# A change to a kernel

A Trainium2 kernel in raw Bass. Each change is traced through the code before it is run; then its result is given, and at the end why.

## The inputs

The reference program's inputs, by name, type and shape:

~~~text
x: float32 [1250, 512]
src: int32 [20000]
dst: int32 [20000]
edge_attr_512: float32 [20000, 512]
L0_gnn_Wq: float32 [512, 512]
L0_gnn_bq: float32 [512]
L0_gnn_Wr: float32 [512, 1536]
L0_gnn_br: float32 [512]
L0_gnn_Wk: float32 [512, 512]
L0_gnn_bk: float32 [512]
L0_gnn_Wv: float32 [512, 512]
L0_gnn_bv: float32 [512]
L0_gnn_Wo: float32 [512, 512]
L0_gnn_bo: float32 [512]
L0_gnn_gamma: float32 [512]
L0_gnn_beta: float32 [512]
L0_mix_w_qkv: float32 [512, 1536]
L0_mix_w_proj: float32 [512, 512]
L0_mix_b_proj: float32 [512]
L0_ffn_w_up: float32 [256, 512]
L0_ffn_w_down: float32 [512, 256]
~~~

## The kernel

This version passes the check below. Parts that the changes do not touch are left out, as marked.

~~~python
import numpy as np
import concourse.bass as bass
# ... lines 3 to 8 stand in the diff
ACT = mybir.ActivationFunctionType
AX = mybir.AxisListType
P = 128
N, D, E, H = 1250, 512, 20000, 8
DH = D // H
C = D // P
NT = -(-N // P)
NP = NT * P
NLAST = N - (NT - 1) * P
ET = -(-E // P)
ELAST = E - (ET - 1) * P
HW = DH + 1
ROW = H * HW
TROW = ROW + H
QROW = D + H
# ... lines 24 to 33 left out
def bc(ap, n):
    return ap.unsqueeze(len(ap.shape)).to_broadcast(list(ap.shape) + [n])
def layer(nc, x, src, dst, ef, Wq, bq, Wr, br, Wk, bk, Wv, bv, Wo, bo, gamma, beta,
          w_qkv, w_proj, b_proj, w_up, w_down, out):
    q_table = nc.dram_tensor("q_table", [NP, QROW], F32, kind="Internal").ap()
    kv_table = nc.dram_tensor("kv_table", [NP, 2 * D], F32, kind="Internal").ap()
    merge = [nc.dram_tensor(f"merge{i}", [NP, TROW], F32, kind="Internal").ap() for i in range(2)]
    top = ExitStack()
    with top:
        def keep(name, shape, dt=F32):
            return top.enter_context(nc.sbuf_tensor(name, shape, dt))
        ident = keep("ident", [P, P])
        xnT = keep("xnT", [P, C, NP])
# ... lines 47 to 53 stand in the diff
                return mid.enter_context(nc.sbuf_tensor(name, shape, dt))
# ... lines 55 to 67 stand in the diff
        def sem(name):
            return ctx.enter_context(nc.semaphore(name))
        raw = sb("raw", [P, C, D])
        raw2 = sb("raw2", [P, C, D])
        wr = sb("wr", [P, C, 3 * D])
        WkT = sb("WkT", [P, C, D])
        WvT = sb("WvT", [P, C, D])
        br_col = sb("br_col", [P, C])
        bkv = sb("bkv", [1, 2 * D])
        stats = sb("stats", [P, NT, 6])
# ... lines 78 to 84 stand in the diff
        ident_step, ones_set = sem("ident_step"), sem("ones_set")
# ... lines 86 to 92 stand in the diff
        @block.sync
        def _(sp):
            sp.wait_ge(x_clear, 1)
            sp.dma_start(res[:, 0:NT - 1, :], x[0:(NT - 1) * P, :].rearrange("(t p) d -> p t d", p=P)).then_inc(x_in, 16)
            sp.dma_start(res[0:NLAST, NT - 1, :], x[(NT - 1) * P:N, :]).then_inc(x_in, 16)
            for i, (w, _) in enumerate(weights):
# ... lines 99 to 102 left out
        def _(pool):
            pool.memset(ident[:, :], 0.0).then_inc(ident_step, 1)
            pool.memset(ones[:, :], 1.0).then_inc(ones_set, 1)
            pool.wait_ge(ident_step, 1)
            pool.affine_select(out=ident[:, :], in_=ident[:, :], compare_op=ALU.not_equal, fill=1.0, base=0,
                               pattern=[[-1, P]], channel_multiplier=1).then_inc(ident_step, 1)
        @block.vector
        def _(dve):
            dve.memset(res[:, NT - 1, :], 0.0).then_inc(x_clear, 1)
            dve.wait_ge(x_in, 32)
            for t in range(NT):
                dve.bn_stats(stats[:, t, :], res[:, t, :]).then_inc(stats_done, 1)
# ... lines 115 to 118 left out
            dve.tensor_scalar(std[:, :], mv[:, :, 1], LN_EPS, None, ALU.add).then_inc(var_eps, 1)
            dve.wait_ge(std_done, 1)
            dve.reciprocal(rstd[:, :], std[:, :]).then_inc(rstd_done, 1)
            dve.wait_ge(rstd_done, 1)
            for t in range(NT):
                if t >= 2:
# ... lines 125 to 130 stand in the diff
                dve.tensor_tensor(kv_bias[0:1, half * D:(half + 1) * D], banks[half][0:1, :],
                                  bkv[0:1, half * D:(half + 1) * D], ALU.add).then_inc(fold_copied, 1)
        @block.scalar
        def _(act):
            act.dma_start(wr[:, :, :], Wr.rearrange("(c p) i -> p c i", p=P)).then_inc(wr_in, 16)
            act.dma_start(br_col[:, :], br.rearrange("(c p) -> p c", p=P),
                              allow_slow_non_contiguous=True).then_inc(small_in, 16)
            act.dma_start(bkv[:, 0:D], bk.unsqueeze(0)).then_inc(small_in, 16)
            act.dma_start(bkv[:, D:2 * D], bv.unsqueeze(0)).then_inc(small_in, 16)
            act.wait_ge(var_eps, 1)
            act.activation(std[:, :], std[:, :], ACT.Sqrt).then_inc(std_done, 1)
            for k in range(4 * C + NT):
                act.wait_ge(turned, k + 1)
                bank = banks[k % 8][:, :].rearrange("p (c o) -> p c o", c=C)
                if k < 4 * C:
                    to = weights[k // C][1][:, :, (k % C) * P:(k % C + 1) * P]
                else:
                    to = xnT[:, :, (k - 4 * C) * P:(k - 4 * C + 1) * P]
                act.activation(to, bank, ACT.Copy).then_inc(copied, 1)
# ... lines 150 to 158 stand in the diff
            for k in range(4 * C + NT):
                if k >= 8:
                    pe.wait_ge(copied, k - 7)
                if k < 4 * C:
                    pe.wait_ge(w_in[k // C], 16)
                    source = raws[(k // C) % 2][:, k % C, :]
                else:
                    pe.wait_ge(xn_done, k - 4 * C + 1)
                    source = xn[:, (k - 4 * C) % 2, :]
                for c in range(C):
                    last = pe.transpose(banks[k % 8][:, c * P:(c + 1) * P], source[:, c * P:(c + 1) * P], ident[:, :])
# ... lines 170 to 172 left out
            for k in range(24):
                part, ic, half = k // 8, k // 2 % C, k % 2
                if k >= 8:
                    pe.wait_ge(fold_copied, k - 7)
                for rc in range(C):
                    last = pe.matmul(banks[k % 8][:, :], wr[:, rc, part * D + ic * P:part * D + (ic + 1) * P],
                                     (WkT, WvT)[half][:, rc, :], start=rc == 0, stop=rc == C - 1)
                last.then_inc(folded, 1)
            pe.wait_ge(small_in, 48)
            pe.wait_ge(fold_copied, 24)
            for half in range(2):
                for rc in range(C):
                    last = pe.matmul(banks[half][0:1, :], br_col[:, rc:rc + 1], (WkT, WvT)[half][:, rc, :],
                                     start=rc == 0, stop=rc == C - 1)
                last.then_inc(folded, 1)
def node_tables(nc, bq, q_table, kv_table, merge, xnT, ones, WqT, Mn, kv_bias, v2):
    with ExitStack() as ctx:
        def sb(name, shape, dt=F32):
            return ctx.enter_context(nc.sbuf_tensor(name, shape, dt))
        def sem(name):
            return ctx.enter_context(nc.semaphore(name))
# ... lines 194 to 197 left out
        empty = sb("empty", [P, TROW])
        banks = [ctx.enter_context(nc.psum_tensor(f"nbank{i}", [P, D], F32)) for i in range(5)]
        bq_in, done, empty_set, tables_out = sem("bq_in"), sem("done"), sem("empty_set"), sem("tables_out")
        q_copied, kv_copied, own_mul, own_sum, v2_copied = (
            sem("q_copied"), sem("kv_copied"), sem("own_mul"), sem("own_sum"), sem("v2_copied"))
        q_stored = [sem(f"q_stored{i}") for i in range(2)]
        kv_stored = [sem(f"kv_stored{i}") for i in range(2)]
        block = ctx.enter_context(nc.Block())
        @block.sync
        def _(sp):
            sp.dma_start(bq_row[:, :], bq.unsqueeze(0)).then_inc(bq_in, 16)
            for t in range(NT):
                sp.wait_ge(kv_copied, 2 * (t + 1))
                sp.dma_start(kv_table[t * P:(t + 1) * P, :], kv_out[:, t % 2, :]).then_inc(kv_stored[t % 2], 16)
                sp.wait_ge(own_sum, t + 1)
                sp.dma_start(q_table[t * P:(t + 1) * P, :], q_out[:, t % 2, :]).then_inc(q_stored[t % 2], 16)
# ... lines 214 to 217 left out
        def _(pool):
            pool.memset(empty[:, 0:ROW], 0.0).then_inc(empty_set, 1)
            pool.memset(empty[:, ROW:TROW], NEG).then_inc(empty_set, 1)
            pool.wait_ge(empty_set, 2)
            for i in range(2):
                for t in range(NT):
                    pool.dma_start(merge[i][t * P:(t + 1) * P, :], empty[:, :]).then_inc(tables_out, 16)
            pool.wait_ge(tables_out, 16 * 2 * NT)
        @block.tensor
        def _(pe):
            pe.wait_ge(bq_in, 16)
            for t in range(NT):
                for b in range(5):
# ... lines 231 to 239 left out
                    for c in range(C):
                        rhs = WqT[:, c, :] if b == 0 else Mn[:, (b - 1) // 2, c, ((b - 1) % 2) * D:((b - 1) % 2 + 1) * D]
# ... lines 242 to 248 left out
                    last.then_inc(done, 1)
        @block.scalar
        def _(act):
            for t in range(NT):
                act.wait_ge(done, 5 * t + 1)
                if t >= 2:
                    act.wait_ge(q_stored[t % 2], 16 * (t // 2))
                act.activation(q_out[:, t % 2, 0:D], banks[0][:, :], ACT.Copy).then_inc(q_copied, 1)
                if t >= 2:
                    act.wait_ge(kv_stored[t % 2], 16 * (t // 2))
                for half in range(2):
                    act.wait_ge(done, 5 * t + 2 + half)
                    act.activation(kv_out[:, t % 2, half * D:(half + 1) * D], banks[1 + half][:, :],
                                   ACT.Copy).then_inc(kv_copied, 1)
                act.wait_ge(done, 5 * t + 5)
                act.activation(v2[:, t, :], banks[4][:, :], ACT.Copy).then_inc(v2_copied, 1)
        @block.vector
        def _(dve):
            for t in range(NT):
                dve.wait_ge(done, 5 * t + 4)
# ... lines 269 to 271 left out
                dve.tensor_tensor(own[:, :], banks[3][:, :], q_out[:, t % 2, 0:D], ALU.mult).then_inc(own_mul, 1)
                dve.wait_ge(own_mul, t + 1)
                dve.tensor_reduce(q_out[:, t % 2, D:QROW], own[:, :].rearrange("p (h d) -> p h d", h=H),
                                  AX.X, ALU.add).then_inc(own_sum, 1)
def mix_branch(nc, w_qkv, w_proj, b_proj, xnT, ident, ones, res):
    with ExitStack() as ctx:
        def sb(name, shape, dt=F32):
            return ctx.enter_context(nc.sbuf_tensor(name, shape, dt))
        def sem(name):
            return ctx.enter_context(nc.semaphore(name))
# ... lines 282 to 297 left out
        w_in, wp_in = sem("w_in"), sem("wp_in")
        k_done, v_done, q_done = sem("k_done"), sem("v_done"), sem("q_done")
        low, exped, high = sem("low"), sem("exped"), sem("high")
        v_copied, v_ones, kv_added, kvd_zero, kvd_done = (
            sem("v_copied"), sem("v_ones"), sem("kv_added"), sem("kvd_zero"), sem("kvd_done"))
        y_done, z_eps, z_inv, y_scaled, y_turned, yT_copied, p_done, res_done = (
            sem("y_done"), sem("z_eps"), sem("z_inv"), sem("y_scaled"), sem("y_turned"), sem("yT_copied"),
            sem("p_done"), sem("res_done"))
# ... lines 306 to 308 left out
        def _(sp):
            sp.dma_start(w[:, :, :], w_qkv.rearrange("(c p) o -> p c o", p=P)).then_inc(w_in, 16)
            sp.dma_start(wp[:, :, :], w_proj.rearrange("(c p) o -> p c o", p=P)).then_inc(wp_in, 16)
            sp.dma_start(bp[:, :], b_proj.unsqueeze(0)).then_inc(wp_in, 16)
        @block.gpsimd
        def _(pool):
            pool.memset(v1[:, :, :, DH:HW], 1.0).then_inc(v_ones, 1)
            pool.memset(kvd[:, :, :], 0.0).then_inc(kvd_zero, 1)
        @block.vector
        def _(dve):
            for t in range(NT):
                dve.wait_ge(k_done, t + 1)
# ... lines 321 to 326 left out
                dve.scalar_tensor_tensor(kf[:, t % 2, :], kb[t % 2][:, :], 0.0, big[:, t % 2, :],
                                         ALU.max, ALU.add).then_inc(high, 1)
            for j, (c, n0, nn) in enumerate(QJ):
# ... lines 330 to 334 left out
                dve.scalar_tensor_tensor(qfT[:, c, n0:n0 + nn], kb[t % 2][:, 0:nn], 0.0, big[:, t % 2, 0:nn],
                                         ALU.max, ALU.add).then_inc(high, 1)
            dve.wait_ge(kv_added, NT)
            dve.wait_ge(kvd_zero, 1)
            for c in range(C):
                dve.tensor_copy(kvd[0:DH, c, 0:HW], kvb[c][0:DH, 0:HW]).then_inc(kvd_done, 1)
                dve.tensor_copy(kvd[DH:P, c, HW:PAIR], kvb[c][DH:P, HW:PAIR]).then_inc(kvd_done, 1)
            for t in range(NT):
# ... lines 343 to 345 left out
                for b in range(2):
                    heads = kb[b][:, 0:2 * PAIR].rearrange("p (h e) -> p h e", e=HW)
                    dve.tensor_scalar(z[:, 0, 4 * b:4 * b + 4], heads[:, :, DH], MIX_EPS, None,
                                      ALU.add).then_inc(z_eps, 1)
# ... lines 350 to 354 left out
                for b in range(2):
                    heads = kb[b][:, 0:2 * PAIR].rearrange("p (h e) -> p h e", e=HW)
                    dve.tensor_tensor(y[:, t % 2, b * 256:(b + 1) * 256].rearrange("p (h d) -> p h d", d=DH),
                                      heads[:, :, 0:DH], bc(z[:, 1, 4 * b:4 * b + 4], DH), ALU.mult).then_inc(y_scaled, 1)
                dve.wait_ge(p_done, t + 1)
                dve.tensor_tensor(res[:, t, :], vb[1][:, :], res[:, t, :], ALU.add).then_inc(res_done, 1)
        @block.scalar
        def _(act):
            for t in range(NT):
# ... lines 364 to 367 left out
                act.wait_ge(v_done, t + 1)
# ... lines 369 to 371 left out
                act.activation(v1[:, t % 2, :, 0:DH], vb[t % 2][:, :].rearrange("p (h d) -> p h d", h=H),
                               ACT.Copy).then_inc(v_copied, 1)
# ... lines 374 to 378 left out
            for t in range(NT):
# ... lines 380 to 382 left out
                act.activation(yT[:, t % 2, :], vb[0][:, :], ACT.Copy).then_inc(yT_copied, 1)
        @block.tensor
        def _(pe):
# ... lines 386 to 394 left out
            for t in range(NT):
                if t >= 2:
                    pe.wait_ge(high, t - 1)
                for c in range(C):
                    last = pe.matmul(kb[t % 2][:, :], xnT[:, c, t * P:(t + 1) * P], w[:, c, D:2 * D],
                                     start=c == 0, stop=c == C - 1)
                last.then_inc(k_done, 1)
                if t >= 2:
                    pe.wait_ge(v_copied, t - 1)
                for c in range(C):
                    last = pe.matmul(vb[t % 2][:, :], xnT[:, c, t * P:(t + 1) * P], w[:, c, 2 * D:3 * D],
                                     start=c == 0, stop=c == C - 1)
                last.then_inc(v_done, 1)
# ... lines 408 to 410 left out
            for j, (c, n0, nn) in enumerate(QJ):
                pe.wait_ge(high, NT + j - 1)
                for k in range(C):
                    last = pe.matmul(kb[(NT + j) % 2][:, 0:nn], w[:, k, c * P:(c + 1) * P], xnT[:, k, n0:n0 + nn],
# ... lines 415 to 420 left out
            for t in range(NT):
# ... lines 422 to 430 left out
                for c in range(C):
                    last = pe.transpose(vb[0][:, c * P:(c + 1) * P], y[:, t % 2, c * P:(c + 1) * P], ident[:, :])
                last.then_inc(y_turned, 1)
                pe.wait_ge(yT_copied, t + 1)
                if t >= 1:
                    pe.wait_ge(res_done, t)
# ... lines 437 to 443 stand in the diff
        def two(name, shape, dt=F32):
            return [sb(f"{name}{u}", shape, dt) for u in range(2)]
        def sem(name):
            return ctx.enter_context(nc.semaphore(name))
        ident16 = sb("ident16", [P, 4, P], BF16)
        pick = sb("pick", [3 * H, H, P], BF16)
# ... lines 450 to 459 stand in the diff
        count = sb("count", [P, 1])
        put_id = two("put_id", [P, 1], I32)
        kv = two("kv", [P, 2 * D])
        qc = two("qc", [P, QROW])
        old = two("old", [P, TROW])
        new = two("new", [P, TROW])
        score0 = sb("score_sum", [P, H])
        score = two("score", [P, H])
        rest = sb("rest", [P, 2, H])
# ... lines 469 to 476 stand in the diff
        psV = ctx.enter_context(nc.psum_tensor("psV", [P, D], F32))
        psB = ctx.enter_context(nc.psum_tensor("psB", [P, 2, D], F32))
        psS = ctx.enter_context(nc.psum_tensor("psS", [P, 2, D], F32))
        psA = ctx.enter_context(nc.psum_tensor("psA", [P, 2 * D], BF16))
        consts = sem("consts")
# ... lines 482 to 497 stand in the diff
        def over_tiles(eng, engine, body):
            body(0, 0, P)
            body(0, 1, P)
            with nc.Fori(1, J, engines=[engine]) as i:
                j = eng.snap(i)
                body(j, 0, P)
                body(j, 1, P)
            body(J, 0, ELAST)
        def later(j):
            return not (isinstance(j, int) and j == 0)
        def fixed(eng):
            eng.wait_ge(consts, 8)
        def value(eng, v):
            if not isinstance(v, int):
                v = eng.snap(v)
                eng.compute_val(v)
            return v
        @block.sync
        def _(sp):
            def load(j, u, r):
                t = 2 * j + u
                row, before_last, dmas = value(sp, t * P), value(sp, t - 1), value(sp, 16 * j)
                if later(j):
                    fixed(sp)
                    sp.wait_ge(putid_ready, before_last)
                    sp.wait_ge(kv_in[u], dmas)
                    sp.wait_ge(q_in[u], dmas)
                    sp.wait_ge(old_in[u], dmas)
                    sp.wait_ge(turned, before_last)
                sp.dma_start(src_id[u][0:r, :], src[bass.ds(row, r)].unsqueeze(1)).then_inc(ids_in[u], 16)
                sp.dma_start(dst_id[u][0:r, :], dst[bass.ds(row, r)].unsqueeze(1)).then_inc(ids_in[u], 16)
                sp.dma_start(dst_row[u][0:r, 0:r],
                             dst[bass.ds(row, r)].unsqueeze(0).to_broadcast([r, r])).then_inc(ids_in[u], 16)
                sp.dma_start(efs[u][0:r, :], ef[bass.ds(row, r), :]).then_inc(ef_in[u], 16)
            over_tiles(sp, mybir.EngineType.SP, load)
        @block.gpsimd
        def _(pool):
# ... lines 535 to 540 left out
            pool.affine_select(out=before[:, :], in_=before[:, :], compare_op=ALU.is_gt, fill=0.0, base=0,
                               pattern=[[-1, P]], channel_multiplier=1).then_inc(consts, 1)
            for part in range(3):
                pool.wait_ge(consts, 5 + part)
                pool.affine_select(out=pick[:, :, :], in_=pick[:, :, :], compare_op=ALU.not_equal, fill=1.0,
                                   base=-H * part, pattern=[[-1, H], [0, P]], channel_multiplier=1).then_inc(consts, 1)
# ... lines 547 to 567 stand in the diff
                    pool.wait_ge(v_added, before_last)
# ... lines 569 to 583 stand in the diff
        def _(act):
            def turn(j, u, r):
                t = 2 * j + u
# ... lines 587 to 605 stand in the diff
            with nc.Fori(1, J, engines=[mybir.EngineType.Activation]) as i:
                j = act.snap(i)
                turn(j, 0, P)
                rest_of(j - 1, 1, P)
                turn(j, 1, P)
                rest_of(j, 0, P)
            turn(J, 0, ELAST)
            rest_of(J - 1, 1, P)
            rest_of(J, 0, ELAST)
        @block.vector
        def _(dve):
# ... lines 617 to 626 stand in the diff
            def tile(j, u, r):
# ... lines 628 to 638 stand in the diff
                                  ALU.mult).then_inc(apart_ready, 1)
                dve.wait_ge(consts, 5)
                if not first:
                    dve.wait_ge(putid_ready, t)
                dve.tensor_tensor_reduce(out=junk[0:r, 0:r], in0=same[u][0:r, 0:r], in1=before[0:r, 0:r], scale=OOB,
                                         scalar=0.0, op0=ALU.mult, op1=ALU.add,
                                         accum_out=count[0:r, 0:1]).then_inc(counted, 1)
# ... lines 646 to 652 stand in the diff
                dve.wait_ge(k_added, t + 1)
                dve.wait_ge(q_in[u], 16 * (j + 1))
                dve.tensor_tensor(psK[0:r, :], psK[0:r, :], qc[u][0:r, 0:D], ALU.mult).then_inc(k_times_q, 1)
                dve.wait_ge(k_times_q, t + 1)
                dve.tensor_reduce(score0[0:r, :], psK[0:r, :].rearrange("p (h d) -> p h d", h=H), AX.X,
# ... lines 658 to 664 stand in the diff
                    dve.wait_ge(parts_turned, t)
                dve.tensor_copy(parts[0:r, 0:H], score[u][0:r, :]).then_inc(part_step, 1)
                dve.wait_ge(part_step, 4 * t + 1)
                dve.tensor_tensor(rest[0:r, 0, :], score[u][0:r, :], parts[0:r, 0:H], ALU.subtract).then_inc(part_step, 1)
                dve.wait_ge(part_step, 4 * t + 2)
                dve.tensor_copy(parts[0:r, H:2 * H], rest[0:r, 0, :]).then_inc(part_step, 1)
                dve.wait_ge(part_step, 4 * t + 3)
                dve.tensor_tensor(rest[0:r, 1, :], rest[0:r, 0, :], parts[0:r, H:2 * H], ALU.subtract).then_inc(part_step, 1)
                dve.wait_ge(part_step, 4 * t + 4)
                dve.tensor_copy(parts[0:r, 2 * H:3 * H], rest[0:r, 1, :]).then_inc(parts_ready, 1)
                dve.wait_ge(v_done, t + 1)
                dve.tensor_tensor(psV[0:r, :], psV[0:r, :], kv[u][0:r, D:2 * D], ALU.add).then_inc(v_added, 1)
                if not first:
                    merge_step(j if u == 1 else j - 1, 1 - u, P)
                dve.wait_ge(spread, t + 1)
                dve.tensor_reduce(top[u][0:r, :], psB[0:r, :, 0:4 * r].rearrange("p b (h e) -> p b h e", h=4), AX.X,
                                  ALU.max).then_inc(top_ready, 1)
# ... lines 682 to 699 stand in the diff
        def _(pe):
            def turn(j, u, r):
                t = 2 * j + u
                pe.wait_ge(ef_in[u], 16 * (j + 1))
                if not (isinstance(t, int) and t == 0):
                    pe.wait_ge(efT_ready, t)
                for c in range(C):
                    last = pe.transpose(psT[:, c * P:c * P + r], efs[u][0:r, c * P:(c + 1) * P], ident[0:r, 0:r])
# ... lines 708 to 714 stand in the diff
                for b in range(2):
# ... lines 716 to 737 stand in the diff
                pe.transpose(psA[0:3 * H, 0:r], parts[0:r, :], ident16[0:r, 0, 0:r]).then_inc(parts_turned, 1)
                if not first:
                    sum_step(j if u == 1 else j - 1, 1 - u, P)
                pe.wait_ge(partsT_ready, t + 1)
                pe.wait_ge(apart_ready, t + 1)
                if not first:
                    pe.wait_ge(top_ready, t)
# ... lines 745 to 755 left out
            with nc.Fori(1, J - 1, engines=[mybir.EngineType.PE]) as i:
                j = pe.snap(i)
                tile(j, 0, P, (j, 1, P))
                tile(j, 1, P, (j + 1, 0, P))
            tile(J - 1, 0, P, (J - 1, 1, P))
            tile(J - 1, 1, P, (J, 0, ELAST))
            tile(J, 0, ELAST, None)
            sum_step(J, 0, ELAST)
def gnn_end(nc, merge, bo, gamma, beta, ident, xnT, v2, WoT, res):
    with ExitStack() as ctx:
        def sb(name, shape, dt=F32):
            return ctx.enter_context(nc.sbuf_tensor(name, shape, dt))
        def sem(name):
            return ctx.enter_context(nc.semaphore(name))
        rows = sb("rows", [P, 2, 2, TROW])
# ... lines 771 to 773 left out
        part = sb("part", [P, 2, ROW])
        tot = sb("tot", [P, ROW])
# ... lines 776 to 780 left out
        col = sb("col", [P, 3, C])
# ... lines 782 to 784 left out
        banks = [ctx.enter_context(nc.psum_tensor(f"gbank{i}", [P, D], F32)) for i in range(4)]
        rows_in = [sem(f"rows_in{i}") for i in range(2)]
        col_in, step, dif_done, scl_done, g_done, g_turned, gT_done, o_done, oT_done, bn, sd_in, sd_out, norm, back, added = (
            sem(n) for n in ("col_in", "merge_link", "dif_done", "scl_done", "g_done", "g_turned", "gT_done", "o_done",
# ... lines 789 to 791 left out
        REAL = [(0, 512), (512, 512), (1024, N - 1024)]
        @block.sync
        def _(sp):
            for i, v in enumerate((bo, gamma, beta)):
                sp.dma_start(col[:, i, :], v.rearrange("(c p) -> p c", p=P),
                              allow_slow_non_contiguous=True).then_inc(col_in, 16)
            for t in range(NT):
                if t >= 2:
                    sp.wait_ge(g_done, t - 1)
                for i in range(2):
                    sp.dma_start(rows[:, t % 2, i, :], merge[i][t * P:(t + 1) * P, :]).then_inc(rows_in[t % 2], 16)
        @block.vector
        def _(dve):
# ... lines 805 to 809 left out
            for t in range(NT):
                a = rows[:, t % 2, :, :]
                dve.wait_ge(rows_in[t % 2], 32 * (t // 2 + 1))
                link(dve.tensor_tensor(nmax[:, :], a[:, 0, ROW:TROW], a[:, 1, ROW:TROW], ALU.max))
                for i in range(2):
                    last = dve.tensor_tensor(dif[:, i, :], a[:, i, ROW:TROW], nmax[:, :], ALU.subtract)
                    last.then_inc(dif_done, 1)
                dve.wait_ge(scl_done, t + 1)
                for i in range(2):
                    link(dve.tensor_tensor(part[:, i, :].rearrange("p (h e) -> p h e", e=HW),
# ... lines 820 to 833 left out
                dve.tensor_tensor(g[:, t % 2, :], g[:, t % 2, :], own[:, :], ALU.add).then_inc(g_done, 1)
                dve.wait_ge(g_done, t + 1)
            dve.wait_ge(col_in, 48)
            for j, (c, n0, nn) in enumerate(OJ):
                dve.wait_ge(o_done, j + 1)
                dve.scalar_tensor_tensor(oT[:, c, n0:n0 + nn], banks[j % 4][:, 0:nn], col[:, 0, c:c + 1],
                                         xnT[:, c, n0:n0 + nn], ALU.add, ALU.add).then_inc(oT_done, 1)
# ... lines 841 to 845 left out
            dve.tensor_scalar(sd[:, 0, :], mv[:, :, 1], LN_EPS, None, ALU.add).then_inc(sd_in, 1)
# ... lines 847 to 851 left out
            for c in range(C):
                dve.tensor_scalar(oT[:, c, :], oT[:, c, :], sd[:, 3, c:c + 1], sd[:, 2, c:c + 1], ALU.mult,
                                  ALU.add).then_inc(norm, 1)
            for t in range(NT):
                dve.wait_ge(back, t + 1)
                dve.tensor_tensor(res[:, t, :], banks[t % 4][:, :], res[:, t, :], ALU.add).then_inc(added, 1)
        @block.scalar
        def _(act):
            for t in range(NT):
                act.wait_ge(dif_done, 2 * (t + 1))
                act.activation(scl[:, :, :], dif[:, :, :], ACT.Exp, scale=SCALE).then_inc(scl_done, 1)
                act.wait_ge(g_turned, t + 1)
                act.activation(gT[:, :, t * P:(t + 1) * P], banks[t % 4][:, :].rearrange("p (c e) -> p c e", c=C),
                               ACT.Copy).then_inc(gT_done, 1)
# ... lines 866 to 891 left out
def ffn(nc, w_up, w_down, ident, res, out):
    with ExitStack() as ctx:
        def sb(name, shape, dt=F32):
            return ctx.enter_context(nc.sbuf_tensor(name, shape, dt))
        def sem(name):
            return ctx.enter_context(nc.semaphore(name))
# ... lines 898 to 905 left out
        sums = sb("sums", [P, 2])
# ... lines 907 to 911 left out
        xn = sb("fxn", [P, D])
# ... lines 913 to 925 left out
        py = [ctx.enter_context(nc.psum_tensor(f"py{i}", [P, D], F32)) for i in range(2)]
        w_in, cst, idb, step, total, sd_in, sd_out = (sem(n) for n in (
            "fw_in", "fcst", "fidb", "ffn_link", "w_total", "fsd_in", "fsd_out"))
        w_ready, w_turned, w_copied = sem("w_ready"), sem("fw_turned"), sem("fw_copied")
        x_ready, x_turned, xT_ready, h_done, h_ready, h_turned, hT_ready, y_done, y_ready = (sem(n) for n in (
            "fx_ready", "fx_turned", "fxT_ready", "fh_done", "fh_ready", "fh_turned", "fhT_ready", "fy_done", "fy_ready"))
        stored = [sem(f"stored{i}") for i in range(2)]
# ... lines 933 to 947 left out
        def _(dve):
# ... lines 949 to 953 left out
            dve.tensor_copy(ident_b[:, :], ident[:, :]).then_inc(idb, 1)
# ... lines 955 to 968 left out
            dve.tensor_scalar(sd[:, 0, :], mv[:, :, 1], LN_EPS, None, ALU.add).then_inc(sd_in, 1)
# ... lines 970 to 1113 left out
~~~

## The check

Each version is built for the chip and then run in the instruction-level simulator with its race detector on. The run must end, and the outputs must be finite and agree with the reference within bounds. A version can fail by a data race, a semaphore race, a deadlock, NaN or inf, wrong values, a read of memory that it has not written, or a refusal by the build. The simulator fills memory that was never written with NaN and refuses most reads of bytes that still belong to an earlier tile.

## Change 1, to the kernel above

~~~diff
--- before.py
+++ after.py
@@ -3,6 +3,7 @@
 from concourse import mybir
 from contextlib import ExitStack
 F32 = mybir.dt.float32
+F32R = mybir.dt.float32r
 BF16 = mybir.dt.bfloat16
 I32 = mybir.dt.int32
 ALU = mybir.AluOpType
@@ -47,7 +48,8 @@
         res = keep("res", [P, NT, D])
         v2 = keep("v2", [P, NT, D])
         WoT = keep("WoT", [P, C, D])
-        Me = keep("Me", [P, C, 2 * D])
+        Me_hi = keep("Me_hi", [P, C, 2 * D], F32R)
+        Me_lo = keep("Me_lo", [P, C, 2 * D], F32R)
         ones = keep("ones", [1, P])
         with ExitStack() as mid:
             def sb(name, shape, dt=F32):
@@ -55,13 +57,13 @@
             Mn = sb("Mn", [P, 2, C, 2 * D])
             WqT = sb("WqT", [P, C, D])
             kv_bias = sb("kv_bias", [1, 2 * D])
-            prepare(nc, x, Wq, bq, Wr, br, Wk, bk, Wv, bv, Wo, ident, ones, xnT, res, WqT, WoT, Me, Mn, kv_bias)
+            prepare(nc, x, Wq, bq, Wr, br, Wk, bk, Wv, bv, Wo, ident, ones, xnT, res, WqT, WoT, Me_hi, Me_lo, Mn, kv_bias, v2)
             node_tables(nc, bq, q_table, kv_table, merge, xnT, ones, WqT, Mn, kv_bias, v2)
         mix_branch(nc, w_qkv, w_proj, b_proj, xnT, ident, ones, res)
-        edges(nc, src, dst, ef, q_table, kv_table, merge, ident, Me)
+        edges(nc, src, dst, ef, q_table, kv_table, merge, ident, Me_hi, Me_lo)
         gnn_end(nc, merge, bo, gamma, beta, ident, xnT, v2, WoT, res)
         ffn(nc, w_up, w_down, ident, res, out)
-def prepare(nc, x, Wq, bq, Wr, br, Wk, bk, Wv, bv, Wo, ident, ones, xnT, res, WqT, WoT, Me, Mn, kv_bias):
+def prepare(nc, x, Wq, bq, Wr, br, Wk, bk, Wv, bv, Wo, ident, ones, xnT, res, WqT, WoT, Me_hi, Me_lo, Mn, kv_bias, v2):
     with ExitStack() as ctx:
         def sb(name, shape, dt=F32):
             return ctx.enter_context(nc.sbuf_tensor(name, shape, dt))
@@ -78,7 +80,7 @@
         mv = sb("mv", [P, NT, 2])
         std = sb("std", [P, NT])
         rstd = sb("rstd", [P, NT])
-        xn = sb("xn", [P, 2, D])
+        xn = v2[:, 0:2, :]
         banks = [ctx.enter_context(nc.psum_tensor(f"bank{i}", [P, D], F32)) for i in range(8)]
         x_clear, x_in, w_in = sem("x_clear"), sem("x_in"), [sem(f"w_in{i}") for i in range(4)]
         wr_in, small_in = sem("wr_in"), sem("small_in")
@@ -86,7 +88,7 @@
         stats_done, mv_done, var_eps, std_done, rstd_done, xn_done = (
             sem("stats_done"), sem("mv_done"), sem("var_eps"), sem("std_done"), sem("rstd_done"), sem("xn_done"))
         turned, copied = sem("turned"), sem("copied")
-        folded, fold_copied = sem("folded"), sem("fold_copied")
+        folded, fold_copied, hi_ready = sem("folded"), sem("fold_copied"), sem("hi_ready")
         block = ctx.enter_context(nc.Block())
         raws = [raw, raw2]
         weights = [(Wk, WkT), (Wv, WvT), (Wq, WqT), (Wo, WoT)]
@@ -125,6 +127,11 @@
                     dve.wait_ge(turned, 4 * C + t - 1)
                 dve.tensor_scalar(xn[:, t % 2, :], res[:, t, :], mv[:, t, 0:1], rstd[:, t:t + 1],
                                   ALU.subtract, ALU.mult).then_inc(xn_done, 1)
+            for k in range(16, 24):
+                ic, half = k // 2 % C, k % 2
+                dve.wait_ge(hi_ready, k - 15)
+                dve.tensor_tensor(Me_lo[:, ic, half * D:(half + 1) * D], banks[k % 8][:, :],
+                                  Me_hi[:, ic, half * D:(half + 1) * D].bitcast(F32), ALU.subtract).then_inc(fold_copied, 1)
             dve.wait_ge(small_in, 48)
             for half in range(2):
                 dve.wait_ge(folded, 24 + half + 1)
@@ -150,9 +157,11 @@
             for k in range(24):
                 act.wait_ge(folded, k + 1)
                 part, ic, half = k // 8, k // 2 % C, k % 2
-                to = (Me[:, ic, half * D:(half + 1) * D] if part == 2
-                      else Mn[:, part, ic, half * D:(half + 1) * D])
-                act.activation(to, banks[k % 8][:, :], ACT.Copy).then_inc(fold_copied, 1)
+                if part == 2:
+                    act.activation(Me_hi[:, ic, half * D:(half + 1) * D], banks[k % 8][:, :], ACT.Copy).then_inc(hi_ready, 1)
+                else:
+                    act.activation(Mn[:, part, ic, half * D:(half + 1) * D], banks[k % 8][:, :],
+                                   ACT.Copy).then_inc(fold_copied, 1)
         @block.tensor
         def _(pe):
             pe.wait_ge(ident_step, 2)
@@ -437,7 +446,7 @@
                 for c in range(C):
                     pe.matmul(vb[1][:, :], yT[:, t % 2, c * P:(c + 1) * P], wp[:, c, :], start=c == 0, stop=False)
                 pe.matmul(vb[1][:, :], ones[:, :], bp[:, :], start=False, stop=True).then_inc(p_done, 1)
-def edges(nc, src, dst, ef, q_table, kv_table, merge, ident, Me):
+def edges(nc, src, dst, ef, q_table, kv_table, merge, ident, Me_hi, Me_lo):
     with ExitStack() as ctx:
         def sb(name, shape, dt=F32):
             return ctx.enter_context(nc.sbuf_tensor(name, shape, dt))
@@ -450,10 +459,11 @@
         before = sb("before", [P, P])
         efs = two("efs", [P, D])
         efT = two("efT", [P, C, P])
+        efT_hi = two("efT_hi", [P, C, P], F32R)
+        efT_lo = two("efT_lo", [P, C, P], F32R)
         src_id = two("src_id", [P, 1], I32)
         dst_id = two("dst_id", [P, 1], I32)
         dst_row = two("dst_row", [P, P], I32)
-        dst_f = two("dst_f", [P, 1])
         same = two("same", [P, P])
         apart = two("apart", [P, P], BF16)
         junk = sb("junk", [P, P])
@@ -469,8 +479,8 @@
         parts = sb("parts", [P, 3 * H], BF16)
         partsT = sb("partsT", [3 * H, P], BF16)
         top = two("top", [P, H])
-        diff = two("diff", [P, 3 * H])
-        expd = two("expd", [P, 3 * H])
+        diff = two("diff", [P, 2 * H])
+        expd = two("expd", [P, 2 * H])
         wv = two("wv", [P, H, HW])
         psT = ctx.enter_context(nc.psum_tensor("psT", [P, D], F32))
         psK = ctx.enter_context(nc.psum_tensor("psK", [P, D], F32))
@@ -482,16 +492,17 @@
         ids_in, ef_in, kv_in, q_in, old_in, put = ([sem(f"{n}{u}") for u in range(2)] for n in
                                                    ("ids_in", "ef_in", "kv_in", "q_in", "old_in", "put"))
         turned, efT_ready, k_done, v_done = sem("ef_turned"), sem("efT_ready"), sem("k_edges"), sem("v_edges")
-        dstf_ready, same_ready, apart_ready, counted, putid_ready = (
-            sem("dstf_ready"), sem("same_ready"), sem("apart_ready"), sem("counted"), sem("putid_ready"))
+        same_ready, apart_ready, counted, putid_ready = (
+            sem("same_ready"), sem("apart_ready"), sem("counted"), sem("putid_ready"))
         k_added, k_times_q, k_summed, score_ready = (
             sem("k_added"), sem("k_times_q"), sem("k_summed"), sem("score_ready"))
         part_step, parts_ready, parts_turned, partsT_ready, spread = (
             sem("part_step"), sem("parts_ready"), sem("parts_turned"), sem("partsT_ready"), sem("spread"))
-        v_added, top_ready, newmax_ready, diff_step, diff_ready, exp_ready = (
-            sem("v_added"), sem("top_ready"), sem("newmax_ready"), sem("diff_step"), sem("diff_ready"), sem("exp_ready"))
-        wv_ready, summed, sum_scaled, old_scaled, new_ready = (
-            sem("wv_ready"), sem("summed"), sem("sum_scaled"), sem("old_scaled"), sem("new_ready"))
+        v_added, top_ready, newmax_ready, diff_ready, exp_ready = (
+            sem("v_added"), sem("top_ready"), sem("newmax_ready"), sem("diff_ready"), sem("exp_ready"))
+        efT_hi_ready, efT_lo_ready, wv_ready = (
+            sem("efT_hi_ready"), sem("efT_lo_ready"), sem("wv_ready"))
+        summed, old_scaled, new_ready = sem("summed"), sem("old_scaled"), sem("new_ready")
         block = ctx.enter_context(nc.Block())
         J = ET // 2
         assert ET % 2 == 1 and ELAST == 32
@@ -547,21 +558,16 @@
             def fetch(out, table, ids, r, done):
                 pool.indirect_dma_start(out=out[0:r, :], out_offset=None, in_=table[:, :],
                                         in_offset=bass.IndirectOffsetOnAxis(ap=ids[0:r, 0:1], axis=0)).then_inc(done, 16)
-            def store(tp, u, r):
-                pool.wait_ge(exp_ready, tp)
-                pool.tensor_tensor(old[u][0:r, 0:ROW].rearrange("p (h e) -> p h e", e=HW),
-                                   old[u][0:r, 0:ROW].rearrange("p (h e) -> p h e", e=HW),
-                                   bc(expd[u][0:r, H:2 * H], HW), ALU.mult).then_inc(old_scaled, 1)
-                fixed(pool)
-                pool.wait_ge(new_ready, tp)
-                pool.wait_ge(putid_ready, tp)
-                pool.indirect_dma_start(out=merge[u][:, :], out_offset=bass.IndirectOffsetOnAxis(ap=put_id[u][0:r, 0:1], axis=0),
-                                        in_=new[u][0:r, :], in_offset=None, bounds_check=N - 1,
-                                        oob_is_err=False).then_inc(put[u], 16)
-            def move(j, u, r):
-                t = 2 * j + u
-                ids, dmas = value(pool, 48 * (j + 1)), value(pool, 16 * j)
-                now, before_last = value(pool, t), value(pool, t - 1)
+            def low_part(t, j, u, r):
+                pool.wait_ge(efT_ready, value(pool, t + 1))
+                pool.wait_ge(efT_hi_ready, value(pool, t + 1))
+                if later(j):
+                    pool.wait_ge(v_done, value(pool, t - 1))
+                pool.tensor_tensor(efT_lo[u][:, :, 0:r], efT[u][:, :, 0:r], efT_hi[u][:, :, 0:r].bitcast(F32),
+                                   ALU.subtract).then_inc(efT_lo_ready, 1)
+            def fetch_edges(t, j, u, r):
+                ids = value(pool, 48 * (j + 1))
+                before_last = value(pool, t - 1)
                 fixed(pool)
                 pool.wait_ge(ids_in[u], ids)
                 if later(j):
@@ -569,15 +575,49 @@
                     pool.wait_ge(score_ready, before_last)
                 fetch(kv[u], kv_table, src_id[u], r, kv_in[u])
                 fetch(qc[u], q_table, dst_id[u], r, q_in[u])
+            def fetch_old(j, u, r):
                 if later(j):
+                    dmas = value(pool, 16 * j)
                     fixed(pool)
                     pool.wait_ge(put[u], dmas)
                 fetch(old[u], merge[u], dst_id[u], r, old_in[u])
-                if isinstance(t, int) and t == 0:
-                    return
-                store(now, 1 - u, P)
-            over_tiles(pool, mybir.EngineType.Pool, move)
-            store(ET, 0, ELAST)
+            def store(t, u, r):
+                done = value(pool, t + 1)
+                fixed(pool)
+                pool.wait_ge(new_ready, done)
+                pool.wait_ge(putid_ready, done)
+                pool.indirect_dma_start(out=merge[u][:, :], out_offset=bass.IndirectOffsetOnAxis(ap=put_id[u][0:r, 0:1], axis=0),
+                                        in_=new[u][0:r, :], in_offset=None, bounds_check=N - 1,
+                                        oob_is_err=False).then_inc(put[u], 16)
+            def scale_old(t, u, r):
+                pool.wait_ge(exp_ready, value(pool, t + 1))
+                pool.tensor_tensor(old[u][0:r, 0:ROW].rearrange("p (h e) -> p h e", e=HW),
+                                   old[u][0:r, 0:ROW].rearrange("p (h e) -> p h e", e=HW),
+                                   bc(expd[u][0:r, H:2 * H], HW), ALU.mult).then_inc(old_scaled, 1)
+            def move(j, u, r, ahead):
+                t = 2 * j + u
+                if ahead is not None:
+                    ja, ua, ra = ahead
+                    low_part(t + 1, ja, ua, ra)
+                    fetch_edges(t + 1, ja, ua, ra)
+                if not (isinstance(t, int) and t == 0):
+                    store(t - 1, 1 - u, P)
+                scale_old(t, u, r)
+                if ahead is not None:
+                    fetch_old(ja, ua, ra)
+            low_part(0, 0, 0, P)
+            fetch_edges(0, 0, 0, P)
+            fetch_old(0, 0, P)
+            move(0, 0, P, (0, 1, P))
+            move(0, 1, P, (1, 0, P))
+            with nc.Fori(1, J - 1, engines=[mybir.EngineType.Pool]) as i:
+                j = pool.snap(i)
+                move(j, 0, P, (j, 1, P))
+                move(j, 1, P, (j + 1, 0, P))
+            move(J - 1, 0, P, (J - 1, 1, P))
+            move(J - 1, 1, P, (J, 0, ELAST))
+            move(J, 0, ELAST, None)
+            store(2 * J, 0, ELAST)
             pool.wait_ge(put[0], 16 * (J + 1))
             pool.wait_ge(put[1], 16 * J)
         @block.scalar
@@ -587,19 +627,34 @@
                 act.wait_ge(turned, t + 1)
                 if later(j):
                     act.wait_ge(v_done, t - 1)
-                act.activation(efT[u][:, :, 0:r], psT[:, :].rearrange("p (c e) -> p c e", c=C)[:, :, 0:r],
-                               ACT.Copy).then_inc(efT_ready, 1)
-            def rest_of(j, u, r):
+                turned_ef = psT[:, :].rearrange("p (c e) -> p c e", c=C)[:, :, 0:r]
+                act.activation(efT_hi[u][:, :, 0:r], turned_ef, ACT.Copy).then_inc(efT_hi_ready, 1)
+                if later(j):
+                    act.wait_ge(efT_lo_ready, t - 1)
+                act.activation(efT[u][:, :, 0:r], turned_ef, ACT.Copy).then_inc(efT_ready, 1)
+            def spread_parts(j, u, r):
                 t = 2 * j + u
                 act.wait_ge(parts_turned, t + 1)
                 if not (isinstance(t, int) and t == 0):
                     act.wait_ge(spread, t)
                 act.activation(partsT[:, 0:r], psA[0:3 * H, 0:r], ACT.Copy).then_inc(partsT_ready, 1)
-                act.wait_ge(diff_ready, t + 1)
+            def weights(j, u, r):
+                t = 2 * j + u
+                act.wait_ge(diff_ready, 2 * (t + 1))
                 if later(j):
-                    act.wait_ge(new_ready, t - 1)
                     act.wait_ge(old_scaled, t - 1)
                 act.activation(expd[u][0:r, :], diff[u][0:r, :], ACT.Exp, scale=SCALE).then_inc(exp_ready, 1)
+                act.wait_ge(exp_ready, t + 1)
+                act.wait_ge(v_added, t + 1)
+                if later(j):
+                    act.wait_ge(summed, t - 1)
+                act.activation(wv[u][0:r, :, DH:HW], expd[u][0:r, 0:H].unsqueeze(2), ACT.Copy).then_inc(wv_ready, 1)
+                for h in range(H):
+                    act.activation(wv[u][0:r, h, 0:DH], psV[0:r, h * DH:(h + 1) * DH], ACT.Copy,
+                                   scale=expd[u][0:r, h:h + 1]).then_inc(wv_ready, 1)
+            def rest_of(j, u, r):
+                spread_parts(j, u, r)
+                weights(j, u, r)
             turn(0, 0, P)
             turn(0, 1, P)
             rest_of(0, 0, P)
@@ -617,10 +672,6 @@
             def merge_step(j, u, r):
                 t = 2 * j + u
                 dve.wait_ge(summed, t + 1)
-                sums = psS[0:r, :, 0:4 * HW].rearrange("p b (h e) -> p b h e", e=HW)
-                dve.tensor_tensor(sums, sums, bc(expd[u][0:r, 2 * H:3 * H].rearrange("p (b h) -> p b h", b=2), HW),
-                                  ALU.mult).then_inc(sum_scaled, 1)
-                dve.wait_ge(sum_scaled, t + 1)
                 dve.wait_ge(old_scaled, t + 1)
                 dve.tensor_tensor(new[u][0:r, 0:ROW].rearrange("p (b e) -> p b e", b=2), psS[0:r, :, 0:4 * HW],
                                   old[u][0:r, 0:ROW].rearrange("p (b e) -> p b e", b=2), ALU.add).then_inc(new_ready, 1)
@@ -628,11 +679,9 @@
                 t = 2 * j + u
                 first = isinstance(t, int) and t == 0
                 dve.wait_ge(ids_in[u], 48 * (j + 1))
-                dve.tensor_copy(dst_f[u][0:r, :], dst_id[u][0:r, :]).then_inc(dstf_ready, 1)
-                dve.wait_ge(dstf_ready, t + 1)
                 if later(j):
                     dve.wait_ge(summed, t - 1)
-                dve.tensor_scalar(same[u][0:r, 0:r], dst_row[u][0:r, 0:r], dst_f[u][0:r, 0:1], None,
+                dve.tensor_scalar(same[u][0:r, 0:r], dst_row[u][0:r, 0:r], dst_id[u][0:r, 0:1], None,
                                   ALU.is_equal).then_inc(same_ready, 1)
                 dve.wait_ge(same_ready, t + 1)
                 dve.tensor_scalar(apart[u][0:r, 0:r], same[u][0:r, 0:r], -1.0, -NEG, ALU.add,
@@ -646,7 +695,7 @@
                 dve.wait_ge(counted, t + 1)
                 if later(j):
                     dve.wait_ge(put[u], 16 * j)
-                dve.tensor_tensor(put_id[u][0:r, :], count[0:r, :], dst_f[u][0:r, :], ALU.add).then_inc(putid_ready, 1)
+                dve.tensor_tensor(put_id[u][0:r, :], count[0:r, :], dst_id[u][0:r, :], ALU.add).then_inc(putid_ready, 1)
                 dve.wait_ge(k_done, t + 1)
                 dve.wait_ge(kv_in[u], 16 * (j + 1))
                 dve.tensor_tensor(psK[0:r, :], psK[0:r, :], kv[u][0:r, 0:D], ALU.add).then_inc(k_added, 1)
@@ -658,7 +707,7 @@
                                   ALU.add).then_inc(k_summed, 1)
                 dve.wait_ge(k_summed, t + 1)
                 if later(j):
-                    dve.wait_ge(diff_ready, t - 1)
+                    dve.wait_ge(diff_ready, 2 * (t - 1))
                 dve.tensor_tensor(score[u][0:r, :], score0[0:r, :], qc[u][0:r, D:QROW], ALU.add).then_inc(score_ready, 1)
                 dve.wait_ge(score_ready, t + 1)
                 if not first:
@@ -682,18 +731,10 @@
                 dve.wait_ge(top_ready, t + 1)
                 dve.wait_ge(old_in[u], 16 * (j + 1))
                 dve.tensor_tensor(new[u][0:r, ROW:TROW], old[u][0:r, ROW:TROW], top[u][0:r, :], ALU.max).then_inc(newmax_ready, 1)
-                dve.tensor_tensor(diff[u][0:r, 0:H], score[u][0:r, :], top[u][0:r, :], ALU.subtract).then_inc(diff_step, 1)
                 dve.wait_ge(newmax_ready, t + 1)
+                dve.tensor_tensor(diff[u][0:r, 0:H], score[u][0:r, :], new[u][0:r, ROW:TROW], ALU.subtract).then_inc(diff_ready, 1)
                 dve.tensor_tensor(diff[u][0:r, H:2 * H], old[u][0:r, ROW:TROW], new[u][0:r, ROW:TROW],
-                                  ALU.subtract).then_inc(diff_step, 1)
-                dve.wait_ge(diff_step, 2 * (t + 1))
-                dve.tensor_tensor(diff[u][0:r, 2 * H:3 * H], top[u][0:r, :], new[u][0:r, ROW:TROW],
                                   ALU.subtract).then_inc(diff_ready, 1)
-                dve.wait_ge(exp_ready, t + 1)
-                dve.wait_ge(v_added, t + 1)
-                dve.tensor_tensor(wv[u][0:r, :, 0:DH], psV[0:r, :].rearrange("p (h d) -> p h d", h=H),
-                                  bc(expd[u][0:r, 0:H], DH), ALU.mult).then_inc(wv_ready, 1)
-                dve.tensor_copy(wv[u][0:r, :, DH:HW], expd[u][0:r, 0:H].unsqueeze(2)).then_inc(wv_ready, 1)
             over_tiles(dve, mybir.EngineType.DVE, tile)
             merge_step(J, 0, ELAST)
         @block.tensor
@@ -708,7 +749,7 @@
                 last.then_inc(turned, 1)
             def sum_step(j, u, r):
                 t = 2 * j + u
-                pe.wait_ge(wv_ready, 2 * (t + 1))
+                pe.wait_ge(wv_ready, 9 * (t + 1))
                 pe.wait_ge(same_ready, t + 1)
                 if not (isinstance(t, int) and t == 0):
                     pe.wait_ge(new_ready, t)
@@ -716,22 +757,26 @@
                     last = pe.matmul(psS[0:r, b, 0:4 * HW], same[u][0:r, 0:r], wv[u][0:r, 4 * b:4 * b + 4, :],
                                      start=True, stop=True)
                 last.then_inc(summed, 1)
+            def product(out, u, col):
+                for c in range(C):
+                    pe.matmul(out[:, :], efT_hi[u][:, c, :], Me_hi[:, c, col:col + D], start=c == 0, stop=False)
+                    pe.matmul(out[:, :], efT_hi[u][:, c, :], Me_lo[:, c, col:col + D], start=False, stop=False)
+                    last = pe.matmul(out[:, :], efT_lo[u][:, c, :], Me_hi[:, c, col:col + D],
+                                     start=False, stop=c == C - 1)
+                return last
             def tile(j, u, r, ahead):
                 t = 2 * j + u
                 first = isinstance(t, int) and t == 0
                 if ahead is not None:
                     turn(*ahead)
-                pe.wait_ge(efT_ready, t + 1)
+                pe.wait_ge(efT_hi_ready, t + 1)
+                pe.wait_ge(efT_lo_ready, t + 1)
                 if not first:
                     pe.wait_ge(k_summed, t)
-                for c in range(C):
-                    last = pe.matmul(psK[0:r, :], efT[u][:, c, 0:r], Me[:, c, 0:D], start=c == 0, stop=c == C - 1)
-                last.then_inc(k_done, 1)
+                product(psK, u, 0).then_inc(k_done, 1)
                 if not first:
-                    pe.wait_ge(wv_ready, 2 * t)
-                for c in range(C):
-                    last = pe.matmul(psV[0:r, :], efT[u][:, c, 0:r], Me[:, c, D:2 * D], start=c == 0, stop=c == C - 1)
-                last.then_inc(v_done, 1)
+                    pe.wait_ge(wv_ready, 9 * t)
+                product(psV, u, D).then_inc(v_done, 1)
                 pe.wait_ge(parts_ready, t + 1)
                 if not first:
                     pe.wait_ge(partsT_ready, t)
~~~

### Trace

1. Hunks in order.
 - `F32R` is added. `Me` becomes `Me_hi`/`Me_lo` [P,4,1024]. `xn` becomes `v2[:, 0:2, :]`.
 - prepare: `hi_ready` is new, DVE writes `Me_lo`, and ACT writes `Me_hi` for k=16..23.
 - edges: `efT_hi`/`efT_lo` are added. `dst_f` and its semaphore go. `diff`/`expd` shrink to 2H. `diff_step` and `sum_scaled` go.
 - Pool: the pipeline is rewritten as `low_part`, `fetch_edges`, `fetch_old`, `store`, `scale_old`.
 - ACT: `turn` reads psT twice, and `weights` now builds `wv` from psV.
 - DVE: the scaling of psS, the third difference and the `wv` writes are removed.
 - PE: `wv_ready` counts 9 per tile, and `product` runs three F32R matmuls per c, on all 128 columns.

2. Does prepare still fit? Bytes per partition:
 - kept: ident 512, xnT 20480, res 20480, v2 20480, WoT 8192, Me_hi 16384, Me_lo 16384, ones 512, in all 103424;
 - mid: Mn 32768, WqT 8192, kv_bias 4096, in all 45056;
 - prepare: raw, raw2, WkT, WvT 32768, wr 24576, bkv 4096, and 416 of small tensors, in all 61856.

 The sum is 210336. The Trainium skill's SBUF page gives 224 − 16, about 208 KiB, usable, so about 2,500 bytes remain. Without the `xn` alias it would not fit. Edges grows by 16384 + 8192 and its tiles are small. The tensor list of `ffn`, which also carries the extra 16384, is left out, so that total cannot be formed.

3. Is the alias safe? In prepare, `xn` slots are written by DVE after the `turned` wait and read by PE. `v2` gets its own data only from ACT in `node_tables`, a later Block, after `done`. No printed line of prepare uses `v2` otherwise.

4. `fold_copied` has two incrementers. Can a wait be met by the wrong one?
 - ACT gives 16 increments for k=0..15. DVE gives 8, each after `dve.wait_ge(hi_ready, k - 15)`.
 - PE at k=8..23 waits for 1..16. The first DVE increment follows ACT's k=16 copy, which follows ACT's k=15 copy. The PSUM page calls the ScalarE queue strict FIFO, and the one-semaphore count `pe.wait_ge(copied, k - 7)` already relies on ACT finishing in order. So increments 1..16 are all ACT's.
 - `pe.wait_ge(fold_copied, 24)` needs all 24. DVE's later two follow `folded` 25 and 26, which follow that wait.
 - Banks 0..7 at k=16..23 are read by ACT, then by DVE after `hi_ready`. The next write, to banks 0 and 1, follows the 24. No collision.
 - `Me_lo` takes one PSUM and one SBUF input, which is legal on VectorE.

5. psT: ACT reads it for `efT_hi`, then for `efT`. For `psT`, PE's `turn` of tile t+1 waits only `efT_ready` t+1. The earlier read is on the same FIFO engine, ahead of the `efT` copy, so it is done by then.

6. Reuse of efT buffers at tile t.
 - `efT_hi[u]` write waits `v_done` t-1, so the products of tile t-2 are over. PE began those only after `efT_lo_ready` t-1, which also covers Pool's read of `efT_hi`.
 - `efT` write waits `efT_lo_ready` t-1, its only reader now being Pool.
 - `efT_lo` write waits `v_done` t-1.

 For the last tile, t=156 with r=32, `product` reads columns 32..127, which still hold tile 154's finite values. Rows 32..127 of psK and psV are then written but read by nobody. Nothing unwritten is touched.

7. Waits that went with removed DVE blocks.
 - DVE no longer waits `exp_ready`. May `diff[u]` of tile t be overwritten under ACT's Exp of t-2? Before the write, `merge_step` of t-1 waits `summed` t; PE waited `wv_ready` 9t; those increments follow ACT's Exp of t-1, and so of t-2.
 - ACT drops `new_ready` before `expd`. Its DVE readers are gone; Pool is covered by `old_scaled` t-1, and ACT's own earlier `wv` reads by `diff_ready` 2(t+1), which stands behind `summed` t and `wv_ready` 9t.
 - `wv[u]` waits `summed` t-1.
 - ACT's psV read waits `v_added` t+1. The next PE write waits `wv_ready` 9t. Nine increments are 1 + H.
 - The read of `expd` as scale follows `act.wait_ge(exp_ready, t + 1)`.

8. `dst_id` is now read by DVE as an int32 pointer scalar. The Trainium skill's page on DVE scalar operands says such a scalar is converted on load; ids below 1250 are exact. SP reloads it after `putid_ready` t-1 and `old_in`, covering both DVE and fetch reads.

9. Pool order for cycles. `move(t)` runs low_part(t+1), fetch_edges(t+1), store(t-1), scale_old(t), fetch_old(t+1).
 - Trip 0: low_part(1) needs ACT's turn(1), whose transposes start PE's tile(0) before any product; ACT issues turn(1) ahead of rest_of(0). store is skipped. scale_old(0) needs the Exp of tile 0, whose old rows came from the prologue.
 - Trip 1: low_part(2) needs `turn(1,0)`, and `v_done` 1 and `efT_lo_ready` 1 from tile 0. `fetch_edges` needs `v_added` 1, `score_ready` 1. store(0) needs `merge_step` of tile 0, run in DVE tile 1, which needs kv of tile 1, fetched in trip 0, and `old_scaled` 1, from trip 0.
 - Middle t: low_part(t+1) needs PE to finish tile t-1, which rests on moves up to t-2 and their fetches. store(t-1) needs PE tile t up to sum_step(t-1), with `efT_lo` and kv from move t-1. scale_old(t) needs old rows fetched in move t-1. SP's load(t+1) needs `old_in` of t-1, fetched in move t-2.
 - End: ET=157, J=78. The loop covers j=1..76, then tiles 154, 155, 156, then `store(156)`. Puts are 79 and 78, matching the final waits.

 No cycle.

10. Merge tables: fetch_old(t+1) waits `put[u]` 16·j after store(t-1), in the same slot, has been issued, so DRAM is ordered. It overwrites the `old` slot of t-1 after `new_ready` t. `new[u]` and `put_id[u]` are rewritten after `put[u]` 16·j.

11. Arithmetic: the new maximum is common to all edges of one destination, so `score - new` inside Exp equals the former product of two exponentials. Hi·hi, hi·lo and lo·hi leave only lo·lo. Exponents stay at or below rounding above zero. Values should agree. `start` is set only at c=0 and by the first product; one group per bank.

12. Remaining doubts: registers for the added `value` calls on Pool, the builder's F32R rules, which the Trainium skill does not fully state, and `ffn` space. None shows a fault in printed lines.

13. Forecast: the riskiest new access is PE's overwrite of psT after two ACT reads, closed by `efT_ready` on ACT's in-order queue. The version is expected to pass, a build refusal being the main residual.

Verdict before the run: it passes the check (chance of passing: 79 in 100).

### Result

The version passed the check.

## Why change 1 passed

A near version failed with a data race:

~~~text
PsumBankConflict: PSUM bank conflict (core 0): Activation READ(psV) and the earlier DVE READ(psV) both use PSUM bank 2, partitions 0-31, and nothing orders them: the earlier instruction is DVE instruction #195 and engine Activation is only synchronized with DVE instructions through #194.
Prior Instruction I-2341 : DVE TensorTensor wait:S[v_added]>=1 out=[dt.float32@wv0_set:[[520, 128], [65, 4], [1, 64]]] in=[dt.float32@psV_set:[[512, 128], [1, 256]], dt.float32@expd0_set:[[16, 128], [1, 4], [0, 64]]] op=AluOpType.mult  update:S[wv_front]++1
[cut]
~~~

From that version to this one (the hunks that bear on the fault; 3 others are left out):

~~~diff
--- before.py
+++ after.py
@@ -650,8 +649,8 @@
                 if later(j):
                     act.wait_ge(summed, t - 1)
-                act.activation(wv[u][0:r, :, DH:HW], expd[u][0:r, 0:H].unsqueeze(2), ACT.Copy).then_inc(wv_back, 1)
-                for h in range(4, H):
+                act.activation(wv[u][0:r, :, DH:HW], expd[u][0:r, 0:H].unsqueeze(2), ACT.Copy).then_inc(wv_ready, 1)
+                for h in range(H):
                     act.activation(wv[u][0:r, h, 0:DH], psV[0:r, h * DH:(h + 1) * DH], ACT.Copy,
-                                   scale=expd[u][0:r, h:h + 1]).then_inc(wv_back, 1)
+                                   scale=expd[u][0:r, h:h + 1]).then_inc(wv_ready, 1)
             def rest_of(j, u, r):
                 spread_parts(j, u, r)
@@ -737,8 +736,4 @@
                 dve.tensor_tensor(diff[u][0:r, H:2 * H], old[u][0:r, ROW:TROW], new[u][0:r, ROW:TROW],
                                   ALU.subtract).then_inc(diff_ready, 1)
-                dve.wait_ge(exp_ready, t + 1)
-                dve.wait_ge(v_added, t + 1)
-                dve.tensor_tensor(wv[u][0:r, 0:4, 0:DH], psV[0:r, 0:4 * DH].rearrange("p (h d) -> p h d", h=4),
-                                  bc(expd[u][0:r, 0:4], DH), ALU.mult).then_inc(wv_front, 1)
             over_tiles(dve, mybir.EngineType.DVE, tile)
             merge_step(J, 0, ELAST)
@@ -782,6 +776,5 @@
                 product(psK, u, 0).then_inc(k_done, 1)
                 if not first:
-                    pe.wait_ge(wv_front, t)
-                    pe.wait_ge(wv_back, 5 * t)
+                    pe.wait_ge(wv_ready, 9 * t)
                 product(psV, u, D).then_inc(v_done, 1)
                 pe.wait_ge(parts_ready, t + 1)
~~~

The weak spot is PSUM tensor `psV`: TensorE writes its one bank, and both VectorE and ScalarE read it, in every tile. In the near version the DVE product and the ACT copies both began after `exp_ready` and `v_added`, with nothing between them. DVE read `psV[0:r, 0:4 * DH]`, and ACT's `for h in range(4, H)` loop read the other columns. The message names DVE #195, which updates `wv_front`, against an Activation read of `psV` in bank 2, partitions 0-31. Activation is ordered only through DVE #194. The ACT instruction is cut, so it is likely one of those copies.

The columns differ and both accesses are reads, yet they conflict. The message shows this, and the Trainium skill's PSUM page says the same of ScalarE and VectorE reads on one bank and quadrant.

The passing version removes DVE's second read, and `for h in range(H)` gives ACT all eight heads. DVE's last access of the tile is then the add that increments `v_added`, and ACT waits `v_added` at t + 1 before reading. In tile t+1, PE waits `wv_ready` 9(t+1) before writing `psV`, and DVE waits `v_done` t+2 before its next add. So ACT and DVE never overlap there.

On a chip. No chip run of this version is shown, and a pass in the simulator leaves that open.

The trace in hindsight. The forecast was right. Step 7 decided it with `v_added` t+1 and the nine `wv_ready` increments, but it did not ask whether ACT and DVE could read `psV` together, nor follow DVE's next add.

One step is false. Step 7, "The next PE write waits `wv_ready` 9t": after ACT's read for tile t, the next PE write is in tile t+1 and waits 9(t+1); 9t guards tile t's own write.

Step 13 put the greatest risk at `psT`; the near run shows `psV` broke.

The space sum of 210336 recounts correctly. Step 12's doubts on Pool registers, F32R rules and `ffn` space rested on left-out lines or unstated rules; the pass settles them for this build and simulator only.

To carry over. When PSUM work moves between VectorE and ScalarE, check that one engine's last access to the bank is ordered before the other's first in each tile, and the reverse into the next tile; disjoint columns and read-only access do not help.
